# A change to a kernel

A Trainium2 kernel in Tile. Each change is traced through the code before it is run; then its result is given, and at the end why.

## The inputs

The reference program's inputs, by name, type and shape:

~~~text
L0_attn_x: float32 [4, 512, 256]
L0_attn_Wq_down: float32 [256, 48]
L0_attn_q_norm_w: float32 [48]
L0_attn_Wq_up: float32 [48, 2048]
L0_attn_Wq_rope: float32 [256, 1024]
L0_attn_Wkv_down: float32 [256, 64]
L0_attn_kv_norm_w: float32 [64]
L0_attn_Wk_up: float32 [64, 2048]
L0_attn_Wv_up: float32 [64, 2048]
L0_attn_Wk_rope: float32 [256, 1024]
L0_attn_Wout: float32 [2048, 256]
L0_ffn_gate_w: float32 [16, 256]
L0_ffn_W1: float32 [16, 176, 256]
L0_ffn_W2: float32 [16, 256, 176]
L0_ffn_W3: float32 [16, 176, 256]
L0_ffn_Ws1: float32 [352, 256]
L0_ffn_Ws2: float32 [256, 352]
L0_ffn_Ws3: float32 [352, 256]
L0_c: float32 [4, 256]
L0_wmod: float32 [256, 1536]
~~~

## The kernel

This version passes the check below. Parts that the changes do not touch are left out, as marked.

~~~python
from collections import deque
from contextlib import ExitStack
import numpy as np
import concourse.bass as bass
import concourse.tile as tile
from concourse import mybir
from concourse.bass import ts
from concourse.masks import make_identity
from concourse._compat import with_exitstack
F32 = mybir.dt.float32
I32 = mybir.dt.int32
AF = mybir.ActivationFunctionType
ALU = mybir.AluOpType
AX = mybir.AxisListType
PSUM = bass.MemoryType.PSUM
DRAM = bass.MemoryType.DRAM
P = 128
B, S, D = 4, 512, 256
NT = S // P
KD = D // P
H, HD, RD = 16, 128, 64
NPAIR = H // 2
DQ, DKV = 48, 64
E, I = 16, 176
NG, TOPG, TOPK = 4, 2, 4
SH = 2 * I
NB = B * NT
T = B * S
I2 = I - P
NFS = (SH + P - 1) // P
LASTS = SH - (NFS - 1) * P
CAP = T
XS = E * CAP + P
NTILE = (T * TOPK + E * (P - 1)) // P
EARLY = -((E * (P - 1) - (T - S) * TOPK) // P)
ROW = D + 2
NOWHERE = 1 << 20
LN_EPS = 1e-5
# ... lines 39 to 45 stand in the diff
SWAP = [i ^ 1 for i in range(32)]
@with_exitstack
def adaln_block(ctx: ExitStack, tc: tile.TileContext, a: dict):
    nc = tc.nc
    const = ctx.enter_context(tc.tile_pool(name="const", bufs=1))
    ident = const.tile([P, P], F32, name="ident")
    make_identity(nc, ident)
    x = const.tile([P, B * NT, D], F32, name="x")
    gw = const.tile([P, KD, E], F32, name="gw")
    before = const.tile([P, E, E], F32, name="before")
    tri = const.tile([P, P], F32, name="tri")
    ones = const.tile([P, P], F32, name="ones")
    kth = const.tile([P, TOPK, E], F32, name="kth")
    first = const.tile([P, E], F32, name="first")
    number = const.tile([P, 1], F32, name="number")
    dest = const.tile([P, NB, TOPK], I32, name="dest")
    modT = const.tile([P, 4, B], F32, name="modT")
    run = const.tile([P, E], F32, name="run")
    zero = const.tile([1, S], F32, name="zero")
    nc.vector.memset(zero, 0.0)
    half = const.tile([P, 2 * NT], F32, name="half")
    nc.vector.memset(half, -0.5)
    dram = ctx.enter_context(tc.tile_pool(name="dram", bufs=1, space=DRAM))
    xs = dram.tile([XS, ROW], F32, name="xs")
    ys = dram.tile([T * TOPK, D], F32, name="ys")
    modd = dram.tile([B, 4, D], F32, name="modd")
    h2d = dram.tile([B, P, KD, S], F32, name="h2d")
    tabs = [dram.tile([n, 2], I32, name=f"tab{i}") for i, n in enumerate((EARLY, NTILE - EARLY))]
    fill = const.tile([P, ROW], F32, name="fill")
    taken = const.tile([P, E], F32, name="taken")
    psum = ctx.enter_context(tc.tile_pool(name="psum", bufs=2, space=PSUM))
    one = ctx.enter_context(tc.tile_pool(name="one", bufs=1))
    mw0 = ctx.enter_context(tc.tile_pool(name="mw0", bufs=MW[0]))
    x_dram = a["x"].rearrange("b (t p) d -> p (b t) d", p=P)
# ... lines 80 to 109 stand in the diff
            si = s[:, t : t + 2].unsqueeze(3).to_broadcast(shape)
# ... lines 111 to 140 stand in the diff
                nc.tensor.matmul(
# ... lines 142 to 147 stand in the diff
            nc.vector.tensor_scalar(s, s, 1.0, None, ALU.add)
# ... lines 149 to 157 stand in the diff
            ms.rearrange("p t (g e) -> p t g e", g=NG),
# ... lines 159 to 165 stand in the diff
        nc.vector.tensor_copy(upto[:, 0, :], run)
        for t in range(NT):
            nc.vector.tensor_tensor(upto[:, t + 1, :], upto[:, t, :], sel[:, t, :], ALU.add)
        nc.vector.tensor_copy(run, upto[:, NT, :])
        yield
# ... lines 171 to 176 stand in the diff
        )
        nc.vector.tensor_tensor(sel, sel, s, ALU.mult)
        tot = one.tile([P, NT], F32, tag="tot", name=f"tot_{b}")
        nc.vector.tensor_reduce(tot, sel, AX.X, ALU.add)
        rt = one.tile([P, NT], F32, tag="rt", name=f"rt_{b}")
        nc.vector.reciprocal(rt, tot)
# ... lines 183 to 194 stand in the diff
            nc.vector.tensor_tensor(
# ... lines 196 to 226 stand in the diff
        ni = small("ni", E, I32)
        v.tensor_scalar(ni, pn, float(P - 1) if late else 0.0, None, ALU.add)
        v.tensor_scalar(ni, ni, 7, None, ALU.arith_shift_right)
        n = small("n", E)
        v.tensor_copy(n, ni)
        if late:
# ... lines 233 to 238 stand in the diff
        v.tensor_tensor(ends, starts, n, ALU.add)
        done = small("done", E + 1)
        v.memset(done[:, 0:1], 1.0)
# ... lines 242 to 247 stand in the diff
            v.tensor_tensor(starts, starts, taken, ALU.subtract)
        else:
            v.tensor_scalar(taken, starts, -1.0, float(EARLY), ALU.mult, ALU.add)
            v.tensor_scalar(taken, taken, 0.0, None, ALU.max)
            v.tensor_tensor(taken, taken, n, ALU.min)
# ... lines 253 to 258 stand in the diff
        v.tensor_scalar(er[:, 1:2], er[:, 1:2], float(E * CAP), None, ALU.min)
        v.tensor_scalar(er[:, 0:1], er[:, 0:1], float(E - 1), None, ALU.min)
        ei = small("ei", 2, I32)
# ... lines 262 to 269 stand in the diff
        rope = aw.tile([P, 2, S], F32, name="rope")
        wqk = aw.tile([DQ, NPAIR, P], F32, name="wqk")
# ... lines 272 to 297 stand in the diff
            for t, n in ((before, "before"), (tri, "tri"), (ones, "ones"), (kth, "kth"), (first, "first"), (number, "number"), (dest, "dest")):
                nc.sync.dma_start(t, a[n])
            nc.sync.dma_start(fill, a["fill"])
            n = XS // P
# ... lines 302 to 340 stand in the diff
                    nc.tensor.matmul(
                        pq[:, i, :], wq[:, g * NPAIR + i, :], wk[:, g * NPAIR + i, :],
                        start=True, stop=True,
                    )
                nc.vector.tensor_scalar(
# ... lines 346 to 378 stand in the diff
                    nc.tensor.matmul(
# ... lines 380 to 389 stand in the diff
            nc.vector.tensor_scalar(ss[:, 0, :], ss[:, 0, :], 1.0 / DKV, RMS_EPS, ALU.mult, ALU.add)
# ... lines 391 to 420 stand in the diff
                d["qb"][j] = big.tile([P, 2, S], F32, tag="qb", name=f"qb_{b}_{j}")
            w, dst = (wqr, d["qb"][j]) if which == "q" else (wkr, d["kb"][j % 2])
            pp = psum.tile([P, S], F32, tag="proj", name=f"pp{which}_{b}_{j}")
            for k in range(KD):
# ... lines 425 to 447 stand in the diff
                pc, d["qb"][j][:, s, ts(t, P)], d["kb"][j % 2][:, s, :], start=True, stop=True
            )
            nm = tmp.tile([P, 1], F32, tag="nm", name=f"nm_{n}", bufs=4)
            nc.vector.tensor_reduce(nm, pc, AX.X, ALU.max, negate=True)
# ... lines 452 to 461 stand in the diff
            for t in range(NT):
                nc.tensor.transpose(pt[:, ts(t, P)], d["es"][s, t][:, ts(k, P)], ident)
            et = tmp.tile([P, S], F32, tag="et", name=f"et_{b}_{j}_{s}_{k}", bufs=8)
            if vector:
                nc.vector.tensor_copy(et, pt)
            else:
                nc.scalar.copy(et, pt)
            d["et"][s, k] = et
        def values(b, j, ks):
            d = st[b]
            if ks[0] == 0:
                d["cx"] = psum.tile([P, S], F32, tag="proj", name=f"cx_{b}_{j}")
            cx = d["cx"]
            for k in ks:
                for s in range(2):
                    nc.tensor.matmul(
# ... lines 478 to 486 stand in the diff
                d["po"] = [
                    psum.tile([P, 2, D], F32, tag=f"po{t2}", bufs=1, name=f"po_{b}_{t2}")
                    for t2 in range(NT // 2)
                ]
                for po in d["po"]:
                    nc.tensor.matmul(
                        po.rearrange("p t d -> p (t d)"), zero[:, 0:P], zero, start=True, stop=False
                    )
            for t in range(NT):
                nc.tensor.matmul(
# ... lines 497 to 565 stand in the diff
        late = int(i >= EARLY)
        at = i - EARLY * late
        _, (e, r) = nc.values_load_multi_w_load_instructions(
            tabs[late][at : at + 1, :], engines=[mybir.EngineType.SP], min_val=0, max_val=E * CAP,
            skip_runtime_bounds_check_because="both are clamped where they are computed",
        )
        e = nc.s_assert_within(
            e, 0, E - 1, skip_runtime_bounds_check_because="clamped where it is computed"
        )
        pool = mw0 if i % sum(MW) < MW[0] else mw
        we = pool.tile([P, KD * 2 * I + D], F32, tag="we", name=f"we_{i}")
        nc.sync.dma_start(we, a["we"][bass.ds(e, 1)].rearrange("o p n -> p (o n)"))
        wl = pool.tile([I2, D], F32, tag="wl", name=f"wl_{i}")
        nc.sync.dma_start(wl, a["wl"][bass.ds(e, 1)].rearrange("o p n -> p (o n)"))
        xt = pool.tile([P, ROW], F32, tag="xt", name=f"xt_{i}")
        d = nc.sync.dma_start(xt, xs[bass.ds(r, P), :])
        if not late:
            tc.declare_no_dep(d.ins, group="late", reason="the last batch's rows come behind these")
        return xt, we, wl
    def turn(xt, i):
        px = psum.tile([P, KD, P], F32, tag="st", bufs=4, name=f"px_{i}")
        for k in range(KD):
            nc.tensor.transpose(px[:, k, :], xt[:, ts(k, P)], ident)
        xT = mt.tile([P, KD, P], F32, tag="xT", name=f"xT_{i}", bufs=3)
        nc.vector.tensor_copy(xT, px)
        return xT
    def hidden(i, xT, we):
        ph = psum.tile([P, 2 * I], F32, tag="proj", name=f"ph_{i}")
        for k in range(KD):
            nc.tensor.matmul(
                ph, xT[:, k, :], we[:, k * 2 * I : (k + 1) * 2 * I],
                start=(k == 0), stop=(k == KD - 1),
# ... lines 598 to 600 left out
        nc.vector.tensor_tensor(g, g, ph[:, I:], ALU.mult)
        return g
    def back(i, g):
        pg = psum.tile([P, 2, P], F32, tag="st", bufs=4, name=f"pgT_{i}")
        nc.tensor.transpose(pg[:, 0, :], g[:, 0:P], ident)
        nc.tensor.transpose(pg[0:I2, 1, :], g[:, P:], ident)
        gT = mt.tile([P, 2, P], F32, tag="gT", name=f"gT_{i}")
        nc.scalar.copy(gT[:, 0, :], pg[:, 0, :])
        nc.vector.tensor_copy(gT[0:I2, 1, :], pg[0:I2, 1, :])
        return gT
    def output(i, gT, xt, we, wl):
        py = psum.tile([P, D], F32, tag=f"po{i % 2}", bufs=1, name=f"py_{i}")
        nc.tensor.matmul(py, gT[:, 0, :], we[:, KD * 2 * I :], start=True, stop=False)
        nc.tensor.matmul(py, gT[0:I2, 1, :], wl, start=False, stop=True)
        y = mt.tile([P, D], F32, tag="y", name=f"y_{i}", bufs=12)
        nc.scalar.activation(y, py, AF.Copy, scale=xt[:, D : D + 1])
        s = nc.gpsimd.indirect_dma_start(
            out=ys[:, :],
            out_offset=bass.IndirectOffsetOnAxis(ap=xt[:, D + 1 : D + 2].bitcast(I32), axis=0),
            in_=y, in_offset=None, bounds_check=T * TOPK - 1, oob_is_err=False,
        )
        tc.declare_no_dep(s.ins, group="out", reason="each row is written once")
        tc.add_to_no_dep_group("out", s.ins)
    loaded, turned, g = {}, {}, {}
    last = route(B - 1)
    for i in range(-2, NTILE):
        if i + 2 < NTILE:
            loaded[i + 2] = load(i + 2)
            turned[i + 2] = turn(loaded[i + 2][0], i + 2)
        if i >= 0:
            gT = back(i, g.pop(i))
        if 0 <= i + 1 < NTILE:
# ... lines 633 to 644 stand in the diff
    ws2 = mt.tile([P, NFS, D], F32, name="ws2", bufs=1)
    nc.sync.dma_start(ws2[:, 0 : NFS - 1, :], a["ws2"][0 : (NFS - 1) * P, :].rearrange("(f p) d -> p f d", p=P))
    nc.sync.dma_start(ws2[0:LASTS, NFS - 1, :], a["ws2"][(NFS - 1) * P : SH, :])
    gb = mt.tile([P, B, D], F32, name="gb", bufs=1)
    nc.sync.dma_start(gb, modd[:, 3, :].unsqueeze(0).to_broadcast([P, B, D]))
    h2T = {}
    for b in range(B):
        h2T[b] = mt.tile([P, KD, S], F32, name=f"h2_{b}", bufs=1)
        nc.sync.dma_start(h2T[b], h2d[b])
    def combine(t):
        yt = mt.tile([P, TOPK, D], F32, tag="yt", name=f"yt_{t}", bufs=4)
        nc.sync.dma_start(
            yt, ys[t * P * TOPK : (t + 1) * P * TOPK, :].rearrange("(p k) d -> p k d", k=TOPK)
        )
        nc.vector.tensor_tensor(yt[:, 0:2, :], yt[:, 0:2, :], yt[:, 2:4, :], ALU.add)
        nc.gpsimd.tensor_tensor(yt[:, 0, :], yt[:, 0, :], yt[:, 1, :], ALU.add)
        nc.vector.tensor_tensor(yt[:, 0, :], yt[:, 0, :], gb[:, t // NT, :], ALU.mult)
        nc.gpsimd.tensor_tensor(x[:, t, :], x[:, t, :], yt[:, 0, :], ALU.add)
    def shared(b):
        gs = []
        for f in range(NFS):
            m = P if f < NFS - 1 else LASTS
            p = [psum.tile([P, S], F32, tag=("st", "proj")[i], bufs=(4, 2)[i], name=f"ps{i}_{b}_{f}") for i in range(2)]
            for i in range(2):
                for k in range(KD):
                    nc.tensor.matmul(
                        p[i][0:m, :], ws13[:, k, i * SH + f * P : i * SH + f * P + m], h2T[b][:, k, :],
                        start=(k == 0), stop=(k == KD - 1),
                    )
            g = mt.tile([P, S], F32, tag="sg", name=f"sg_{b}_{f}", bufs=6)
            nc.scalar.activation(g[0:m, :], p[0][0:m, :], AF.Silu)
            nc.vector.tensor_tensor(g[0:m, :], g[0:m, :], p[1][0:m, :], ALU.mult)
            gs.append(g)
        for t in range(NT):
            pz = psum.tile([P, D], F32, tag="st", bufs=4, name=f"pz_{b}_{t}")
            for f in range(NFS):
                m = P if f < NFS - 1 else LASTS
                nc.tensor.matmul(
                    pz, gs[f][0:m, ts(t, P)], ws2[0:m, f, :], start=(f == 0), stop=(f == NFS - 1)
                )
            z = mt.tile([P, D], F32, tag="z", name=f"z_{b}_{t}", bufs=4)
            nc.vector.tensor_tensor(z, pz, gb[:, b, :], ALU.mult)
# ... lines 687 to 701 left out
def kernel(**inputs):
# ... lines 703 to 709 left out
    fill = np.zeros((P, ROW), np.float32)
    fill[:, D + 1] = np.full(P, NOWHERE, np.int32).view(np.float32)
    token = np.arange(T, dtype=np.int32).reshape(NB, P).T
    arrays = {
# ... lines 714 to 718 left out
        "kvn": np.tile(v["L0_attn_kv_norm_w"], 2).reshape(P, 1),
# ... lines 720 to 753 left out
~~~

## The check

Each version is built for the chip and then run in the instruction-level simulator with its race detector on. The run must end, and the outputs must be finite and agree with the reference within bounds. A version can fail by a data race, a semaphore race, a deadlock, NaN or inf, wrong values, a read of memory that it has not written, or a refusal by the build. The simulator fills memory that was never written with NaN and refuses most reads of bytes that still belong to an earlier tile. Tile gives a tile its slot at its first write; tiles of one tag take their slots in the order in which the code first writes them, while other ready work may be reordered; a deadlock over slots is found when the kernel is built.

## Change 1, to the kernel above

~~~diff
--- before.py
+++ after.py
@@ -39,7 +39,9 @@
 RMS_EPS = 1e-6
 FLIPS = {1: ((0, 0), (0, 1), (0, 2)), 2: ((0, 3), (1, 0), (1, 1)), 5: ((1, 2), (1, 3))}
 VALUES = {6: (0, 1), 7: (2, 3)}
-ROUTE_AT = (0, 4, 5, 6, 12)
+SCALED_BY_ACT = (3, 4, 6, 7)
+DOWN_IN, ROUTE_IN = (0, 3), (1, 2, 6, 7)
+ROUTE_STEPS = 2
 MW = (3, 7)
 THETA = 10000.0
 SCALE = (HD + RD) ** -0.5
@@ -80,30 +82,35 @@
     out_dram = a["out"].rearrange("b (t p) d -> p (b t) d", p=P)
     def rsqrt(out, var, n):
         nc.gpsimd.tensor_tensor(out, var, half[:, 0:n], ALU.pow)
-    def norm(pool, b, name, tag):
+    def norm(pool, b, name, tag, out):
         st = pool.tile([P, NT, 6], F32, tag="st", name=f"st_{name}")
         mv = pool.tile([P, NT, 2], F32, tag="mv", name=f"mv_{name}")
         for t in range(NT):
             nc.vector.bn_stats(st[:, t, :], x[:, b * NT + t, :])
             nc.vector.bn_aggr(mv[:, t, :], st[:, t, :])
+            yield
         ve = pool.tile([P, NT], F32, tag="ve", name=f"ve_{name}")
         nc.vector.tensor_scalar(ve, mv[:, :, 1], LN_EPS, None, ALU.add)
         rs = pool.tile([P, NT], F32, tag="rs", name=f"rs_{name}")
         rsqrt(rs, ve, NT)
         xn = pool.tile([P, NT, D], F32, tag=tag, name=f"xn_{name}")
+        out.append(xn)
+        yield
         for t in range(NT):
             nc.vector.tensor_scalar(
                 xn[:, t, :], x[:, b * NT + t, :], mv[:, t, 0:1], rs[:, t : t + 1],
                 ALU.subtract, ALU.mult,
             )
-        return xn
+            if t % 2:
+                yield
     routed = {}
     rows = {}
     def spread(b):
         rows[b] = one.tile([P, 3, D], F32, tag="rows", name=f"rows_{b}", bufs=2)
         nc.sync.dma_start(rows[b], modd[b : b + 1, 0:3, :].to_broadcast([P, 3, D]))
-    def rank(name, s, n):
+    def rank(name, s, n, out):
         r = one.tile([P, NT, n], F32, tag="rk", name=f"rk_{name}")
+        out.append(r)
         for t in range(0, NT, 2):
             shape = [P, 2, n, n]
             sj = s[:, t : t + 2].unsqueeze(2).to_broadcast(shape)
@@ -111,30 +118,39 @@
             gr = one.tile(shape, F32, tag="gr", name=f"gr_{name}_{t}")
             eq = one.tile(shape, F32, tag="eq", name=f"eq_{name}_{t}")
             nc.vector.tensor_tensor(gr, sj, si, ALU.is_gt)
+            if n > NG:
+                yield
             nc.vector.tensor_tensor(eq, sj, si, ALU.is_equal)
+            if n > NG:
+                yield
             nc.vector.tensor_tensor(
                 eq, eq, before[:, 0:n, 0:n].unsqueeze(1).to_broadcast(shape), ALU.mult
             )
+            if n > NG:
+                yield
             nc.vector.tensor_tensor(gr, gr, eq, ALU.add)
+            if n > NG:
+                yield
             nc.vector.tensor_reduce(r[:, t : t + 2], gr, AX.X, ALU.add)
-        return r
+            yield
     def route(b):
-        xn = norm(one, b, f"f{b}", "xnf")
+        xn = []
+        yield from norm(one, b, f"f{b}", "xnf", xn)
+        xn = xn[0]
         h2T = one.tile([P, KD, S], F32, tag="h2T", name=f"h2T_{b}")
-        nc.gpsimd.tensor_tensor(
-            xn, xn, rows[b][:, 2, :].unsqueeze(1).to_broadcast([P, NT, D]), ALU.mult
-        )
         for t in range(NT):
+            nc.gpsimd.tensor_tensor(xn[:, t, :], xn[:, t, :], rows[b][:, 2, :], ALU.mult)
             nc.gpsimd.tensor_tensor(xn[:, t, :], xn[:, t, :], rows[b][:, 1, :], ALU.add)
-        yield
+        for _ in range(3):
+            yield
         for k in range(KD):
             pt = psum.tile([P, S], F32, tag="st", bufs=4, name=f"pf_{b}_{k}")
             for t in range(NT):
                 nc.tensor.transpose(pt[:, ts(t, P)], xn[:, t, ts(k, P)], ident)
+            yield
             nc.vector.tensor_copy(h2T[:, k, :], pt)
-            if k == KD - 1:
-                nc.sync.dma_start(h2d[b], h2T)
-            yield
+        nc.sync.dma_start(h2d[b], h2T)
+        yield
         pg = psum.tile([P, NT, E], F32, tag="st", bufs=4, name=f"pgate_{b}")
         for t in range(NT):
             for k in range(KD):
@@ -142,6 +158,7 @@
                     pg[:, t, :], h2T[:, k, ts(t, P)], gw[:, k, :],
                     start=(k == 0), stop=(k == KD - 1),
                 )
+        yield
         s = one.tile([P, NT, E], F32, tag="s", name=f"s_{b}")
         if b < B - 1:
             nc.scalar.activation(s, pg, AF.Exp, scale=-1.0)
@@ -149,9 +166,12 @@
             nc.vector.reciprocal(s, s)
         else:
             nc.scalar.activation(s, pg, AF.Sigmoid)
+        yield
         gs = one.tile([P, NT, NG], F32, tag="gs", name=f"gs_{b}")
         nc.vector.tensor_reduce(gs, s.rearrange("p t (g e) -> p t g e", g=NG), AX.X, ALU.max)
-        gm = rank(f"g{b}", gs, NG)
+        gm = []
+        yield from rank(f"g{b}", gs, NG, gm)
+        gm = gm[0]
         nc.vector.tensor_scalar(gm, gm, float(TOPG), None, ALU.is_lt)
         ms = one.tile([P, NT, E], F32, tag="ms", name=f"ms_{b}")
         nc.vector.tensor_tensor(
@@ -159,7 +179,9 @@
             s.rearrange("p t (g e) -> p t g e", g=NG),
             gm.unsqueeze(3).to_broadcast([P, NT, NG, E // NG]), ALU.mult,
         )
-        r = rank(f"e{b}", ms, E)
+        r = []
+        yield from rank(f"e{b}", ms, E, r)
+        r = r[0]
         sel = one.tile([P, NT, E], F32, tag="sel", name=f"sel_{b}")
         nc.vector.tensor_scalar(sel, r, float(TOPK), None, ALU.is_lt)
         upto = one.tile([P, NT + 1, E], F32, tag="upto", name=f"upto_{b}")
@@ -171,6 +193,7 @@
         pp = psum.tile([P, NT, E], F32, tag="st", bufs=4, name=f"ppos_{b}")
         nc.tensor.matmul(pp, tri, sel, start=True, stop=False)
         nc.tensor.matmul(pp, ones, upto[:, 0:NT, :], start=False, stop=True)
+        yield
         sv = one.tile([P, NT, 2, E], F32, tag="sv", name=f"sv_{b}")
         nc.vector.tensor_tensor(
             sv[:, :, 0, :], pp, first.unsqueeze(1).to_broadcast([P, NT, E]), ALU.add
@@ -183,12 +206,14 @@
         nc.vector.tensor_tensor(
             sv[:, :, 1, :], sel, rt.unsqueeze(2).to_broadcast([P, NT, E]), ALU.mult
         )
+        yield
         shape = [P, NT, TOPK, E]
         eq = one.tile(shape, F32, tag="eq", name=f"eqk_{b}")
         nc.vector.tensor_tensor(
             eq, r.unsqueeze(2).to_broadcast(shape), kth.unsqueeze(1).to_broadcast(shape),
             ALU.is_equal,
         )
+        yield
         sw = one.tile([P, 2, NT, TOPK], F32, tag="sw", name=f"sw_{b}")
         for i in range(2):
             m = one.tile(shape, F32, tag="gr", name=f"mk_{b}_{i}")
@@ -196,31 +221,35 @@
                 m, eq, sv[:, :, i, :].unsqueeze(2).to_broadcast(shape), ALU.mult
             )
             nc.vector.tensor_reduce(sw[:, i], m, AX.X, ALU.add)
+            yield
         si = one.tile([P, NT, TOPK], I32, tag="si", name=f"si_{b}", bufs=2)
         nc.vector.tensor_copy(si, sw[:, 0])
-        routed[b] = xn, sw, si
-    def dispatch(b, t):
-        xn, sw, si = routed[b]
-        h = one.tile([P, TOPK, ROW], F32, tag="hr", name=f"hr_{b}_{t}", bufs=2)
-        nc.vector.tensor_copy(
-            h[:, :, 0:D], xn[:, t, :].unsqueeze(1).to_broadcast([P, TOPK, D])
-        )
-        nc.vector.tensor_copy(h[:, :, D], sw[:, 1, t, :])
-        nc.vector.tensor_copy(h[:, :, D + 1].bitcast(I32), dest[:, b * NT + t, :])
-        for k in range(TOPK):
-            i = nc.gpsimd.indirect_dma_start(
-                out=xs[:, :],
-                out_offset=bass.IndirectOffsetOnAxis(ap=si[:, t, k : k + 1], axis=0),
-                in_=h[:, k, :], in_offset=None, bounds_check=XS - 1, oob_is_err=False,
+        for t in range(NT):
+            h = one.tile([P, TOPK, ROW], F32, tag="hr", name=f"hr_{b}_{t}", bufs=2)
+            nc.vector.tensor_copy(
+                h[:, :, 0:D], xn[:, t, :].unsqueeze(1).to_broadcast([P, TOPK, D])
             )
-            tc.declare_no_dep(i.ins, group="scatter", reason="each row is written once")
-            tc.add_to_no_dep_group("scatter", i.ins)
-            if b == B - 1:
-                tc.add_to_no_dep_group("late", i.ins)
+            nc.vector.tensor_copy(h[:, :, D], sw[:, 1, t, :])
+            nc.vector.tensor_copy(h[:, :, D + 1].bitcast(I32), dest[:, b * NT + t, :])
+            for k in range(TOPK):
+                i = nc.gpsimd.indirect_dma_start(
+                    out=xs[:, :],
+                    out_offset=bass.IndirectOffsetOnAxis(ap=si[:, t, k : k + 1], axis=0),
+                    in_=h[:, k, :], in_offset=None, bounds_check=XS - 1, oob_is_err=False,
+                )
+                tc.declare_no_dep(i.ins, group="scatter", reason="each row is written once")
+                tc.add_to_no_dep_group("scatter", i.ins)
+                if b == B - 1:
+                    tc.add_to_no_dep_group("late", i.ins)
+            for _ in range(3):
+                yield
+        if b >= B - 2:
+            yield from schedule(b - B + 2)
     def schedule(late):
         n_tiles = NTILE - EARLY if late else EARLY
         pn = psum.tile([P, E], F32, tag="st", bufs=4, name=f"pn_{late}")
         nc.tensor.matmul(pn, ones, run, start=True, stop=True)
+        yield
         def small(name, w, dt=F32):
             return one.tile([P, w], dt, tag=f"sch_{name}", name=f"{name}_{late}")
         v = nc.vector
@@ -233,6 +262,7 @@
             v.tensor_tensor(n, n, taken, ALU.subtract)
         m = one.tile([P, E, E], F32, tag="gr", name=f"m_{late}")
         v.tensor_tensor(m, before, n.unsqueeze(1).to_broadcast([P, E, E]), ALU.mult)
+        yield
         starts = small("starts", E)
         v.tensor_reduce(starts, m, AX.X, ALU.add)
         ends = small("ends", E)
@@ -242,6 +272,7 @@
         v.tensor_scalar(done[:, 1:], ends, number, None, ALU.is_le)
         er = small("er", 2)
         v.tensor_reduce(er[:, 0:1], done[:, 1:], AX.X, ALU.add)
+        yield
         its = small("its", E)
         v.tensor_tensor(its, done[:, 0:E], done[:, 1:], ALU.subtract)
         if late:
@@ -253,6 +284,7 @@
         v.tensor_tensor(its, its, starts, ALU.mult)
         past = small("past", 1)
         v.tensor_reduce(past, its, AX.X, ALU.add)
+        yield
         v.tensor_tensor(past, number, past, ALU.subtract)
         v.tensor_scalar(past, past, float(P), None, ALU.mult)
         v.scalar_tensor_tensor(er[:, 1:2], er[:, 0:1], float(CAP), past, ALU.mult, ALU.add)
@@ -262,8 +294,13 @@
         v.tensor_copy(ei, er)
         nc.sync.dma_start(tabs[late], ei[0:n_tiles, :])
     order = ExitStack()
+    order.enter_context(
+        tc.manual_schedule(engines={getattr(mybir.EngineType, e) for e in ("PE", "DVE", "Activation", "SP")})
+    )
     with ExitStack() as actx:
         aw = actx.enter_context(tc.tile_pool(name="aw", bufs=1))
+        big = actx.enter_context(tc.tile_pool(name="big", bufs=2))
+        tmp = actx.enter_context(tc.tile_pool(name="tmp", bufs=2))
         wdown = aw.tile([P, KD, DKV + DQ], F32, name="wdown")
         wqr = aw.tile([P, KD, H * RD], F32, name="wqr")
         wkr = aw.tile([P, KD, H * RD], F32, name="wkr")
@@ -272,26 +309,36 @@
         wvo = aw.tile([P, NPAIR, D], F32, name="wvo")
         qn = aw.tile([DQ, 1], F32, name="qn")
         kvn = aw.tile([P, 1], F32, name="kvn")
-        with tc.tile_pool(name="setup", bufs=1) as sp:
-            cT = sp.tile([P, KD, B], F32, name="cT")
-            wmod = sp.tile([P, KD, 6 * D], F32, name="wmod")
-            wq = sp.tile([P, H, DQ], F32, name="wq")
-            wk = sp.tile([P, H, DKV], F32, name="wk")
-            wv = sp.tile([P, H, DKV], F32, name="wv")
-            wo = sp.tile([P, H, D], F32, name="wo")
-            nc.sync.dma_start(cT, a["cT"].rearrange("(k p) b -> p k b", p=P))
-            nc.sync.dma_start(x[:, 0:NT, :], x_dram[:, 0:NT, :])
-            nc.scalar.dma_start(wmod, a["wmod"].rearrange("(k p) n -> p k n", p=P))
-            nc.sync.dma_start(wdown, a["wdown"].rearrange("(k p) n -> p k n", p=P))
-            nc.sync.dma_start(qn, a["qn"])
-            nc.sync.dma_start(kvn, a["kvn"])
-            nc.scalar.dma_start(wq, a["wqT"].rearrange("(h p) r -> p h r", p=P))
-            nc.scalar.dma_start(wk, a["wkT"].rearrange("(h p) r -> p h r", p=P))
-            nc.sync.dma_start(wqr, a["wqr"].rearrange("(k p) n -> p k n", p=P))
-            nc.sync.dma_start(wkr, a["wkr"].rearrange("(k p) n -> p k n", p=P))
-            nc.sync.dma_start(rope, a["rope"])
-            nc.scalar.dma_start(wv, a["wvT"].rearrange("(h p) r -> p h r", p=P))
-            nc.scalar.dma_start(wo, a["wo"].rearrange("(h p) d -> p h d", p=P))
+        cT = aw.tile([P, KD, B], F32, name="cT")
+        sc = aw.tile([P, KD, B], F32, name="sc")
+        wm = a["wmod"].rearrange("(k p) n -> p k n", p=P)
+        wmod = [one.tile([P, KD, 2 * D], F32, tag="xnf", name="wmod0")]
+        wq = one.tile([P, H, DQ], F32, tag="h2T", name="wq")
+        wk = big.tile([P, H, DKV], F32, tag="qb", name="wk")
+        wv = [tmp.tile([P, H // 2, DKV], F32, tag="e", name=f"wv{i}", bufs=12) for i in range(2)]
+        wo = [tmp.tile([P, 2, D], F32, tag="et", name=f"wo{i}", bufs=8) for i in range(NPAIR)]
+        nc.sync.dma_start(cT, a["cT"].rearrange("(k p) b -> p k b", p=P))
+        nc.sync.dma_start(x[:, 0:NT, :], x_dram[:, 0:NT, :])
+        nc.sync.dma_start(wmod[0], wm[:, :, 0 : 2 * D])
+        nc.sync.dma_start(wdown, a["wdown"].rearrange("(k p) n -> p k n", p=P))
+        nc.sync.dma_start(kvn, a["kvn"])
+        nc.sync.dma_start(qn, a["qn"])
+        nc.sync.dma_start(wqr, a["wqr"].rearrange("(k p) n -> p k n", p=P))
+        nc.sync.dma_start(wq, a["wqT"].rearrange("(h p) r -> p h r", p=P))
+        nc.sync.dma_start(wk, a["wkT"].rearrange("(h p) r -> p h r", p=P))
+        nc.sync.dma_start(rope, a["rope"])
+        nc.sync.dma_start(wkr, a["wkr"].rearrange("(k p) n -> p k n", p=P))
+        wvT = a["wvT"].rearrange("(h p) r -> p h r", p=P)
+        woT = a["wo"].rearrange("(h p) d -> p h d", p=P)
+        for i in range(2):
+            nc.sync.dma_start(wv[i], wvT[:, ts(i, H // 2), :])
+        for i in range(NPAIR):
+            nc.sync.dma_start(wo[i], woT[:, ts(i, 2), :])
+        nc.vector.memset(run, 0.0)
+        def rest():
+            for i in range(2):
+                wmod.append(big.tile([P, KD, 2 * D], F32, tag=f"kb{i}", name=f"wmod{i + 1}"))
+                nc.sync.dma_start(wmod[-1], wm[:, :, (2 + 2 * i) * D : (4 + 2 * i) * D])
             for b in range(1, B):
                 nc.sync.dma_start(x[:, ts(b, NT), :], x_dram[:, ts(b, NT), :])
             nc.sync.dma_start(gw, a["gw"].rearrange("(k p) n -> p k n", p=P))
@@ -302,39 +349,19 @@
             xsv = xs.rearrange("(p n) c -> p n c", p=P)
             for i in range(0, n, 32):
                 m = min(32, n - i)
-                nc.sync.dma_start(xsv[:, i : i + m, :], fill.unsqueeze(1).to_broadcast([P, m, ROW]))
-            nc.vector.memset(run, 0.0)
-            sc = sp.tile([P, KD, B], F32, name="sc")
+                nc.gpsimd.dma_start(xsv[:, i : i + m, :], fill.unsqueeze(1).to_broadcast([P, m, ROW]))
+        def modulate():
             nc.scalar.activation(sc, cT, AF.Silu)
             pm = psum.tile([P, 4, B], F32, tag="st", bufs=4, name="pm")
             for m in range(4):
                 for k in range(KD):
                     nc.tensor.matmul(
-                        pm[:, m, :], wmod[:, k, ts(m, P)], sc[:, k, :],
+                        pm[:, m, :], wmod[0][:, k, ts(m, P)], sc[:, k, :],
                         start=(k == 0), stop=(k == KD - 1),
                     )
             nc.vector.tensor_copy(modT, pm)
             nc.vector.tensor_scalar(modT[:, 2:4, :], modT[:, 2:4, :], 1.0, None, ALU.add)
-            def gate_floor(g, sign):
-                nc.vector.tensor_scalar(sign, g, 0.0, 2.0, ALU.is_ge, ALU.mult)
-                nc.vector.tensor_scalar(sign, sign, -1.0, None, ALU.add)
-                nc.vector.tensor_tensor(g, g, sign, ALU.mult)
-                nc.vector.scalar_tensor_tensor(g, g, 0.25, sign, ALU.max, ALU.mult)
-            mod = sp.tile([B, 4, D], F32, name="mod")
-            for i in range(2):
-                pg = psum.tile([B, 2, D], F32, tag="proj", name=f"pg_{i}")
-                for k in range(KD):
-                    nc.tensor.matmul(
-                        pg.rearrange("b i d -> b (i d)"), sc[:, k, :],
-                        wmod[:, k, (2 + 2 * i) * D : (4 + 2 * i) * D],
-                        start=(k == 0), stop=(k == KD - 1),
-                    )
-                nc.vector.tensor_copy(mod[:, 2 * i : 2 * i + 2, :], pg)
-            nc.vector.tensor_scalar(mod[:, 2], mod[:, 2], 1.0, None, ALU.add)
-            for i in (0, 3):
-                sgn = sp.tile([B, D], F32, tag="sgn", name=f"sgn_{i}")
-                gate_floor(mod[:, i], sgn)
-            nc.sync.dma_start(modd, mod)
+        def absorb():
             for g in range(2):
                 pq = psum.tile([DQ, NPAIR, DKV], F32, tag="st", bufs=4, name=f"pwqk_{g}")
                 for i in range(NPAIR):
@@ -346,33 +373,56 @@
                     wqk[:, ts(g, NPAIR // 2), :].rearrange("p j (i r) -> p (j i) r", i=2),
                     pq, qn, SCALE, ALU.mult, ALU.mult,
                 )
-            nc.gpsimd.tensor_scalar(wqr, wqr, SCALE, None, ALU.mult)
+        def gates():
             for g in range(NPAIR // 2):
-                pv = psum.tile([P, 2, D], F32, tag="proj", name=f"pwvo_{g}")
+                pv = psum.tile([P, 2, D], F32, tag="st", bufs=4, name=f"pwvo_{g}")
                 for i in range(2):
                     for s in range(2):
                         h = 4 * g + 2 * i + s
                         nc.tensor.matmul(
-                            pv[s * 64 : (s + 1) * 64, i, :], wv[:, h, :], wo[:, h, :],
-                            start=True, stop=True,
+                            pv[s * 64 : (s + 1) * 64, i, :], wv[h // NPAIR][:, h % NPAIR, :],
+                            wo[h // 2][:, h % 2, :], start=True, stop=True,
                         )
+                yield
                 nc.vector.tensor_scalar(wvo[:, ts(g, 2), :], pv, kvn, None, ALU.mult)
-        big = actx.enter_context(tc.tile_pool(name="big", bufs=2))
-        tmp = actx.enter_context(tc.tile_pool(name="tmp", bufs=2))
+            mod = tmp.tile([B, 4, D], F32, name="mod", bufs=1)
+            for i in range(2):
+                pg = psum.tile([B, 2, D], F32, tag="st", bufs=4, name=f"pg_{i}")
+                for k in range(KD):
+                    nc.tensor.matmul(
+                        pg.rearrange("b i d -> b (i d)"), sc[:, k, :], wmod[1 + i][:, k, :],
+                        start=(k == 0), stop=(k == KD - 1),
+                    )
+                yield
+                nc.vector.tensor_copy(mod[:, 2 * i : 2 * i + 2, :], pg)
+            nc.vector.tensor_scalar(mod[:, 2], mod[:, 2], 1.0, None, ALU.add)
+            for i in (0, 3):
+                yield
+                g = mod[:, i]
+                sign = tmp.tile([B, D], F32, tag="sign", name=f"sign_{i}", bufs=1)
+                nc.vector.tensor_scalar(sign, g, 0.0, 2.0, ALU.is_ge, ALU.mult)
+                nc.vector.tensor_scalar(sign, sign, -1.0, None, ALU.add)
+                nc.vector.tensor_tensor(g, g, sign, ALU.mult)
+                nc.vector.scalar_tensor_tensor(g, g, 0.25, sign, ALU.max, ALU.mult)
+            nc.sync.dma_start(modd, mod)
         st = {}
         def down(b):
             hT = big.tile([P, KD, S], F32, tag="hT", name=f"hT_{b}")
-            xn = norm(one, b, f"a{b}", "xna")
-            yield
+            kb = [big.tile([P, 2, S], F32, tag=f"kb{i}", name=f"kb{i}_{b}") for i in range(2)]
+            d = st[b] = dict(hT=hT, kb=kb, qb={}, e={}, et={}, ctxT={})
+            xn = []
+            yield from norm(one, b, f"a{b}", "xna", xn)
+            xn = xn[0]
             for k in range(KD):
                 pt = psum.tile([P, S], F32, tag="st", bufs=4, name=f"pt_{b}_{k}")
                 for t in range(NT):
                     nc.tensor.transpose(pt[:, ts(t, P)], xn[:, t, ts(k, P)], ident)
+                yield
                 nc.vector.tensor_scalar(
                     hT[:, k, :], pt, modT[:, 2 + k, b : b + 1], modT[:, k, b : b + 1],
                     ALU.mult, ALU.add,
                 )
-                yield
+            yield
             pd = psum.tile([P, NT, DKV + DQ], F32, tag="st", bufs=4, name=f"pd_{b}")
             for t in range(NT):
                 for k in range(KD):
@@ -380,10 +430,12 @@
                         pd[:, t, :], hT[:, k, ts(t, P)], wdown[:, k, :],
                         start=(k == 0), stop=(k == KD - 1),
                     )
+            yield
             cr = one.tile([P, NT, DKV + DQ], F32, tag="cr", name=f"cr_{b}")
             nc.scalar.copy(cr, pd)
             sq = one.tile([P, NT, DKV + DQ], F32, tag="sq", name=f"sq_{b}")
             nc.vector.tensor_tensor(sq, cr, cr, ALU.mult)
+            yield
             ss = one.tile([P, 2, NT], F32, tag="ss", name=f"ss_{b}")
             nc.vector.tensor_reduce(ss[:, 0, :], sq[:, :, 0:DKV], AX.X, ALU.add)
             nc.vector.tensor_reduce(ss[:, 1, :], sq[:, :, DKV:], AX.X, ALU.add)
@@ -391,30 +443,32 @@
             nc.vector.tensor_scalar(ss[:, 1, :], ss[:, 1, :], 1.0 / DQ, RMS_EPS, ALU.mult, ALU.add)
             rr = one.tile([P, 2, NT], F32, tag="rr", name=f"rr_{b}")
             rsqrt(rr.rearrange("p c t -> p (c t)"), ss.rearrange("p c t -> p (c t)"), 2 * NT)
-            ckv = big.tile([P, NT, 2, DKV], F32, tag="ckv", name=f"ckv_{b}")
+            yield
+            ckv = d["ckv"] = big.tile([P, NT, 2, DKV], F32, tag="ckv", name=f"ckv_{b}")
             rk = rr[:, 0, :].unsqueeze(2).to_broadcast([P, NT, DKV])
             for i in range(2):
                 nc.vector.tensor_tensor(ckv[:, :, i, :], cr[:, :, 0:DKV], rk, ALU.mult)
+            yield
+            pk = psum.tile([P, S], F32, tag="st", bufs=4, name=f"pk_{b}")
+            for t in range(NT):
+                nc.tensor.transpose(pk[:, ts(t, P)], ckv[:, t].rearrange("p i r -> p (i r)"), ident)
             cq = one.tile([P, NT, DQ], F32, tag="cq", name=f"cq_{b}")
             nc.vector.tensor_tensor(
                 cq, cr[:, :, DKV:], rr[:, 1, :].unsqueeze(2).to_broadcast([P, NT, DQ]), ALU.mult
             )
             yield
-            pk = psum.tile([P, S], F32, tag="st", bufs=4, name=f"pk_{b}")
-            for t in range(NT):
-                nc.tensor.transpose(pk[:, ts(t, P)], ckv[:, t].rearrange("p i r -> p (i r)"), ident)
-            kb = [big.tile([P, 2, S], F32, tag=f"kb{i}", name=f"kb{i}_{b}") for i in range(2)]
-            for i in range(2):
-                for s in range(2):
-                    r = slice(s * 64, s * 64 + 64)
-                    nc.vector.tensor_scalar(kb[i][r, s, :], pk[r, :], kvn[r, :], None, ALU.mult)
-            yield
             pc = psum.tile([DQ, S], F32, tag="st", bufs=4, name=f"pc_{b}")
             for t in range(NT):
                 nc.tensor.transpose(pc[:, ts(t, P)], cq[:, t, :], ident)
-            cqT = big.tile([DQ, S], F32, tag="cqT", name=f"cqT_{b}")
+            for s in range(2):
+                r = slice(s * 64, s * 64 + 64)
+                nc.vector.tensor_scalar(kb[0][r, s, :], pk[r, :], kvn[r, :], None, ALU.mult)
+            yield
+            for s in range(2):
+                r = slice(s * 64, s * 64 + 64)
+                nc.scalar.activation(kb[1][r, s, :], pk[r, :], AF.Copy, scale=kvn[r, :])
+            cqT = d["cqT"] = big.tile([DQ, S], F32, tag="cqT", name=f"cqT_{b}")
             nc.scalar.copy(cqT, pc)
-            st[b] = dict(hT=hT, ckv=ckv, kb=kb, cqT=cqT, qb={}, e={}, et={}, ctxT={})
         def turned(b, j, which):
             d = st[b]
             if which == "q":
@@ -425,23 +479,28 @@
                 nc.tensor.matmul(
                     pp, w[:, k, ts(j, P)], d["hT"][:, k, :], start=(k == 0), stop=(k == KD - 1)
                 )
-            t1 = tmp.tile([P, S], F32, tag="t1", name=f"t1{which}_{b}_{j}")
-            t2 = tmp.tile([P, S], F32, tag="t2", name=f"t2{which}_{b}_{j}", bufs=1)
-            nc.vector.tensor_tensor(t1, pp, rope[:, 0, :], ALU.mult)
-            nc.vector.tensor_tensor(t2, pp, rope[:, 1, :], ALU.mult)
-            t3 = tmp.tile([P, S], F32, tag="t3", name=f"t3{which}_{b}_{j}", bufs=1)
-            nc.vector.stream_shuffle(t3, t2, SWAP)
-            nc.gpsimd.tensor_tensor(dst[0:64, 1, :], t1[0:64, :], t3[0:64, :], ALU.add)
-            nc.gpsimd.tensor_tensor(dst[64:128, 0, :], t1[64:128, :], t3[64:128, :], ALU.add)
+            def after():
+                t1 = tmp.tile([P, S], F32, tag="t1", name=f"t1{which}_{b}_{j}")
+                t2 = tmp.tile([P, S], F32, tag="t2", name=f"t2{which}_{b}_{j}", bufs=1)
+                nc.vector.tensor_tensor(t2, pp, rope[:, 1, :], ALU.mult)
+                t3 = tmp.tile([P, S], F32, tag="t3", name=f"t3{which}_{b}_{j}", bufs=1)
+                nc.vector.tensor_tensor(t1, pp, rope[:, 0, :], ALU.mult)
+                nc.vector.stream_shuffle(t3, t2, SWAP)
+                nc.gpsimd.tensor_tensor(dst[0:64, 1, :], t1[0:64, :], t3[0:64, :], ALU.add)
+                nc.gpsimd.tensor_tensor(dst[64:128, 0, :], t1[64:128, :], t3[64:128, :], ALU.add)
+            return after
         def absorbed(b, j):
             d = st[b]
             qb = d["qb"][j]
             pa = psum.tile([P, S], F32, tag="proj", name=f"pa_{b}_{j}")
             nc.tensor.matmul(pa, wqk[:, j, :], d["cqT"], start=True, stop=True)
-            nc.scalar.copy(qb[0:64, 0, :], pa[0:64, :])
-            nc.scalar.copy(qb[64:128, 1, :], pa[64:128, :])
-        def scores(b, j, s, t):
+            def after():
+                nc.scalar.copy(qb[0:64, 0, :], pa[0:64, :])
+                nc.scalar.copy(qb[64:128, 1, :], pa[64:128, :])
+            return after
+        def scores(b, j, slot):
             d = st[b]
+            s, t = divmod(slot, NT)
             n = f"{b}_{j}_{s}_{t}"
             pc = psum.tile([P, S], F32, tag="st", bufs=4, name=f"psc_{n}")
             nc.tensor.matmul(
@@ -452,10 +511,15 @@
             e = tmp.tile([P, S], F32, tag="e", name=f"e_{n}", bufs=12)
             den = tmp.tile([P, 1], F32, tag="den", name=f"den_{n}", bufs=4)
             nc.scalar.activation(e, pc, AF.Exp, bias=nm, accum_out=den)
-            rd = tmp.tile([P, 1], F32, tag="rd", name=f"rd_{n}", bufs=4)
-            nc.vector.reciprocal(rd, den)
-            nc.vector.tensor_scalar(e, e, rd, None, ALU.mult)
             d["e"][s, t] = e
+            def after():
+                rd = tmp.tile([P, 1], F32, tag="rd", name=f"rd_{n}", bufs=4)
+                nc.vector.reciprocal(rd, den)
+                if slot in SCALED_BY_ACT:
+                    nc.scalar.activation(e, e, AF.Copy, scale=rd)
+                else:
+                    nc.vector.tensor_scalar(e, e, rd, None, ALU.mult)
+            return after
         def flip(b, j, s, k, vector=False):
             d = st[b]
             pt = psum.tile([P, S], F32, tag="st", bufs=4, name=f"ptr_{b}_{j}_{s}_{k}")
@@ -478,9 +542,11 @@
                         cx[s * 64 : s * 64 + 64, :], d["ckv"][:, k, 0, :], d["et"][s, k],
                         start=(k == 0), stop=(k == NT - 1),
                     )
-            if ks[-1] == NT - 1:
-                d["ctxT"][j] = big.tile([P, S], F32, tag="ctxT", name=f"ctxT_{b}_{j}")
-                nc.vector.tensor_copy(d["ctxT"][j], cx)
+            def after():
+                if ks[-1] == NT - 1:
+                    d["ctxT"][j] = big.tile([P, S], F32, tag="ctxT", name=f"ctxT_{b}_{j}")
+                    nc.scalar.copy(d["ctxT"][j], cx)
+            return after
         def project(b, j):
             d = st[b]
             if j == 0:
@@ -497,69 +563,92 @@
                     d["po"][t // 2][:, t % 2, :], d["ctxT"][j][:, ts(t, P)], wvo[:, j, :],
                     start=False, stop=(j == NPAIR - 1 and t % 2 == 1),
                 )
-            if j == NPAIR - 1:
-                for t2 in range(NT // 2):
-                    o = one.tile([P, 2, D], F32, tag="o", name=f"o_{b}_{t2}", bufs=2)
-                    nc.vector.tensor_tensor(
-                        o, d["po"][t2], rows[b][:, 0, :].unsqueeze(1).to_broadcast([P, 2, D]), ALU.mult
-                    )
-                    xs = x[:, b * NT + 2 * t2 : b * NT + 2 * t2 + 2, :]
-                    nc.gpsimd.tensor_tensor(xs, xs, o, ALU.add)
-        def extra(b, j, slot):
-            if (j, slot) == (6, 0):
-                spread(b)
-            if b > 0:
-                if (j, slot) == (1, 1):
-                    steps["route"] = route(b - 1)
-                if (j, slot) in ((1, 1), (2, 1), (2, 2), (3, 1), (4, 1)):
-                    next(steps["route"], None)
-                if (j, slot) == (5, 1) and b == B - 1:
-                    schedule(0)
-                for t, at in enumerate(((5, 0), (5, 7), (6, 1), (6, 7))):
-                    if at == (j, slot):
-                        dispatch(b - 1, t)
-            if b + 1 < B:
-                if (j, slot) == (1, 2):
-                    steps["down"] = down(b + 1)
-                if slot == 2 and 1 <= j <= 6:
-                    next(steps["down"], None)
-        steps = {}
-        for _ in down(0):
+            def after():
+                if j == NPAIR - 1:
+                    for t2 in range(NT // 2):
+                        o = one.tile([P, 2, D], F32, tag="o", name=f"o_{b}_{t2}", bufs=2)
+                        nc.vector.tensor_tensor(
+                            o, d["po"][t2], rows[b][:, 0, :].unsqueeze(1).to_broadcast([P, 2, D]), ALU.mult
+                        )
+                        xs = x[:, b * NT + 2 * t2 : b * NT + 2 * t2 + 2, :]
+                        nc.gpsimd.tensor_tensor(xs, xs, o, ALU.add)
+            return after
+        steps = {"down": deque(), "route": deque()}
+        def step(kind):
+            q = steps[kind]
+            while q:
+                try:
+                    next(q[0])
+                    return
+                except StopIteration:
+                    q.popleft()
+        def step_all(kind):
+            while steps[kind]:
+                step(kind)
+        first_down = down(0)
+        for _ in range(7):
+            next(first_down)
+        modulate()
+        nc.gpsimd.tensor_scalar(wqr, wqr, SCALE, None, ALU.mult)
+        for _ in range(4):
+            next(first_down)
+        turned(0, 0, "q")()
+        absorb()
+        turned_k = turned(0, 0, "k")
+        for _ in first_down:
             pass
-        turned(0, 0, "q")
-        turned(0, 0, "k")
-        absorbed(0, 0)
+        turned_k()
+        absorbed(0, 0)()
+        rest()
+        steps["route"].append(gates())
         pairs = [(b, j) for b in range(B) for j in range(NPAIR)]
+        then_do = []
         for g, (b, j) in enumerate(pairs):
             prev = pairs[g - 1] if g else None
             then = pairs[g + 1] if g + 1 < len(pairs) else None
             for slot in range(2 * NT):
-                scores(b, j, slot // NT, slot % NT)
+                if (j, slot) == (0, 0) and b + 1 < B:
+                    steps["down"].append(down(b + 1))
+                if (j, slot) == (1, 1) and b:
+                    steps["route"].append(route(b - 1))
+                if (j, slot) == (6, 0):
+                    spread(b)
+                todo, then_do = then_do, [scores(b, j, slot)]
+                for f in todo:
+                    f()
                 if slot == 0 and g > 1:
-                    project(*pairs[g - 2])
+                    then_do.append(project(*pairs[g - 2]))
                 if prev is not None:
                     for s, k in FLIPS.get(slot, ()):
                         flip(*prev, s, k)
                     if slot in VALUES:
-                        values(*prev, VALUES[slot])
+                        then_do.append(values(*prev, VALUES[slot]))
                 if then is not None:
                     if slot == 3:
-                        turned(*then, "q")
+                        then_do.append(turned(*then, "q"))
                     if slot == 4:
-                        turned(*then, "k")
+                        then_do.append(turned(*then, "k"))
                     if slot == 5:
-                        absorbed(*then)
-                extra(b, j, slot)
+                        then_do.append(absorbed(*then))
+                if slot in DOWN_IN or j == 0:
+                    step("down" if steps["down"] else "route")
+                elif slot in ROUTE_IN:
+                    step("route")
+            if j == NPAIR - 2:
+                step_all("down")
             st[b]["es"] = st[b].pop("e")
             st[b]["e"] = {}
         prev = pairs[-1]
-        project(*pairs[-2])
+        for f in then_do:
+            f()
+        step_all("route")
+        project(*pairs[-2])()
         for k in range(NT):
             for s in range(2):
                 flip(*prev, s, k, s == 1)
             if k % 2:
-                values(*prev, (k - 1, k))
-        project(*prev)
+                values(*prev, (k - 1, k))()
+        project(*prev)()
     mw = ctx.enter_context(tc.tile_pool(name="mw", bufs=MW[1]))
     mt = ctx.enter_context(tc.tile_pool(name="mt", bufs=2))
     def load(i):
@@ -633,12 +722,9 @@
             g[i + 1] = hidden(i + 1, turned.pop(i + 1), loaded[i + 1][1])
         if i >= 0:
             output(i, gT, *loaded.pop(i))
-        if i in ROUTE_AT:
-            next(last, None)
-        if i - ROUTE_AT[-1] in (1, 3, 5, 7):
-            dispatch(B - 1, (i - ROUTE_AT[-1]) // 2)
-        if i == ROUTE_AT[-1] + 1:
-            schedule(1)
+        if i >= 0:
+            for _ in range(ROUTE_STEPS):
+                next(last, None)
     order.close()
     ws13 = mt.tile([P, KD, 2 * SH], F32, name="ws13", bufs=1)
     nc.sync.dma_start(ws13, a["ws13"].rearrange("(k p) n -> p k n", p=P))
~~~

### Trace

1. The hunks, in order.
   - Constants: `ROUTE_AT` is replaced by `SCALED_BY_ACT`, `DOWN_IN, ROUTE_IN = (0, 3), (1, 2, 6, 7)` and `ROUTE_STEPS`.
   - `norm`, `rank`, `route` and `schedule` become generators with more yields. `dispatch` is folded into `route`.
   - `order` now enters `tc.manual_schedule` for PE, DVE, Activation and SP.
   - The `setup` pool goes. `wmod[0]` takes tag `xnf`, `wq` takes `h2T`, `wk` takes `qb` (2 bufs), two `wv` tiles take `e` (12), eight `wo` tiles take `et` (8), and `wmod[1..2]` take `kb0`/`kb1`.
   - The setup code splits into `rest`, `modulate`, `absorb` and the generator `gates`, whose PSUM tiles use tag `st` (4 banks).
   - `down` has more yields; `st[b]` is created at its start.
   - `turned`, `absorbed`, `scores`, `values` and `project` return `after` closures, run one slot later.
   - The main loop uses two deques. The expert loop steps `last` twice per trip.

2. Data order in the prologue. `down(0)` yields 4 times for statistics, once after `xn`, and twice in the scaling loop, so seven `next` calls end at the last norm yield. `modulate()` then writes `modT`, and only later does the `tensor_scalar` with `modT[:, 2 + k, b : b + 1]` run. `wq` and `wk` are DMA'd before `absorb()`. The first reads all follow their writes.

3. Prologue slots. `wk` holds one of two `qb` slots and `qb_0_0` takes the other. `absorb()` ends the use of `wk` before `qb_0_1` is written from slot 4 of pair (0, 0). `pp` for k and `pa` are at most two `proj` banks together. This part closes.

4. Do the `gates` products reach their readers? `spread(0)` at (6, 0) reads `modd`, and `project(0, 0)` at j=2, slot 0 reads `wvo[:, 0, :]`. `gates` yields 4 + 2 + 2 = 8 times and ends on its ninth step. At four steps per pair from j=1, it writes `wvo[:, 0:2]` at j=1 slot 2 and `modd` at j=3 slot 1. Both precede their readers in the code.

5. The `proj` banks in the loop: q at slot 3 is read at slot 4, k at 4 is read at 5, `pa` at 5 is read at 6, and `cx` runs from 6 to slot 0 of the next pair. Inside a slot `todo` runs before the new allocations, so at most two are live. `po0`/`po1` of batch b are read by the closure at (b+1, 1) slot 1, before `project(b+1, 0)` at j=2. Both close.

6. The borrowed `et` slots. `wo = [tmp.tile([P, 2, D], F32, tag="et", name=f"wo{i}", bufs=8) for i in range(NPAIR)]` makes 8 tiles for 8 slots, all written by the prologue DMAs. Their only readers are the `gates` matmuls with `wo[h // 2]`: group g reads `wo[2g]` and `wo[2g + 1]`. So when does `gates` first run, compared with the first `et` write?
   - `steps["route"].append(gates())` comes before the loop, but in pair (0, 0) the branch `if slot in DOWN_IN or j == 0:` calls `step("down" if steps["down"] else "route")`. `down(1)` was appended at slot 0.
   - `down(1)` has 16 yields: 7 in the norm, 2 after transposes, then 7 more. Eight slots use eight of them. The queue is never empty in j=0, so `gates` gets no step.
   - At (0, 1) slot 0, 0 is in `DOWN_IN`: again `down`.
   - At (0, 1) slot 1, `ROUTE_IN` gives `gates` its first step, but at the bottom of the slot.

7. The same slot 1 of pair (0, 1), above that step: `for s, k in FLIPS.get(slot, ())` with `1: ((0, 0), (0, 1), (0, 2))`. Three calls of `flip` each take an `st` bank for `pt`, transpose on PE, and then do `nc.scalar.copy(et, pt)` into a tile of tag `et`. The first of these needs an `et` slot while `wo0` to `wo7` hold all eight. It must wait for the release of `wo0`, which waits for the `pwvo_0` matmuls, written later in the code.

8. Can PE still reach the `pwvo_0` matmuls ahead of the blocked copies? That depends on free `st` banks.
   - The eighth step of `down(1)`, at (0, 0) slot 7, transposes into `pt_1_0` and yields.
   - The ninth, at (0, 1) slot 0, reads `pt_1_0`, transposes into `pt_1_1`, and yields. Its reader is the next `down` step, at slot 3.
   - At slot 1, `psc` for (0, 1, 1) takes a bank and is freed by its max and exp, which come before the `et` copies on ACT. Its `e` tile fits: 8 of pair 0, 2 `wv` and 2 new ones make 12.
   - The three flips then hold three banks, and `pt_1_1` holds the fourth.
   - `pv = psum.tile([P, 2, D], F32, tag="st", bufs=4, name=f"pwvo_{g}")` is the fifth live tile.

9. Is there another way for a bank to come free? The three flip banks are freed only by the ACT copies, which wait for `wo0`, hence for `pwvo_0`. `pt_1_1` is freed by a DVE `tensor_scalar` coded at slot 3. Under `manual_schedule` DVE is taken in code order, so the `tensor_reduce` of slot 2 comes first; it needs the slot 2 score matmul, which PE has behind `pwvo_0`. All paths return to `pwvo_0`, which waits for a bank. The cycle is closed.

10. If one bank were free, would it dissolve? `pwvo_0` would release `wo0` and `wo1` only, two slots for three flips of slot 1. The third copy would still wait for `pwvo_1`, written after slot 2's flips. The shortage does not depend on a near miss.

11. The other places, briefly. `kb[1]` scaled on ACT with `scale=kvn[r, :]` uses a per-partition operand, which the Trainium skill allows for an ACTIVATE. ACT reading `pk` while DVE reads it is a same-bank pair, which Tile orders. The scatter and late no-dependency groups keep their calls. `wmod[1..2]` in `kb0`/`kb1` are read by `gates` at j=2, before `kb0_1` is written at j=4. None of these is met before step 9.

12. Weighing: the slot cycle of steps 6 to 9 rests on counts in the printed lines, and it holds on every run that follows the order given to the engines. It is met when slots are assigned, at the build, before any value could be wrong. The remaining doubt is how strictly the manual schedule holds the code order, though the `et` shortage precedes `gates` in code in any case. The forecast is a deadlock over slots.

Verdict before the run: it deadlocks (chance of passing: 6 in 100).

### Result

The version was refused by the build.

~~~text
ValueError: Not enough space for pool "tmp" with 53.375 kb per partition, max_allocated=0 in MemoryType.SB. There was 49.78125 kb per partition left
  Pool allocated at kernel.py:303
  line 837, in kernel: adaln_block(tc, aps)
~~~

## Trying a fix

The message gives `tmp` 53.375 kb where 49.78125 kb is left. The code recounts it: 12 `e` and 8 `et` tiles take 40 kb, `t1`, `t2`, `t3` take 8, `nm`, `den`, `rd` take 0.375, `mod` takes 4 and `sign` 1. The line that opens `mod` in `tmp` sets it off. A repair must find 3.59375 kb. `h2T` in `one` is 4 kb, idle between `absorb()` and `route(0)`, and `gates` ends in between, so `mod` fits there. Behind the message stand steps 6 to 10 of the trace: the `wo` tiles hold every `et` slot when the first `flip` writes, and `wv` likewise crowds `e` at slot 2. All four `pwvo` groups must precede (0, 1) slot 1, so `gates` needs four steps within pair (0, 0).

~~~diff
--- before.py
+++ after.py
@@ -386,5 +386,5 @@
                 yield
                 nc.vector.tensor_scalar(wvo[:, ts(g, 2), :], pv, kvn, None, ALU.mult)
-            mod = tmp.tile([B, 4, D], F32, name="mod", bufs=1)
+            mod = one.tile([B, 4, D], F32, tag="h2T", name="mod")
             for i in range(2):
                 pg = psum.tile([B, 2, D], F32, tag="st", bufs=4, name=f"pg_{i}")
@@ -634,4 +634,6 @@
                     step("down" if steps["down"] else "route")
                 elif slot in ROUTE_IN:
+                    step("route")
+                if g == 0 and slot % 2:
                     step("route")
             if j == NPAIR - 2:
~~~

`tmp` falls to 49.375 kb, 0.40625 under the room, and `one` does not grow. The `pwvo` matmuls now stand at slots 1, 3, 5 and 7 of pair (0, 0), before any `flip`. At (0, 1) slot 1, `pwvo_3` and `pt_1_1` hold two `st` banks; two remain for scores and flips, whose readers need no later matmul. The risk is a fault elsewhere in this large change that the build refusal hid. Chance of passing: 77 in 100.

The patched version passed the check.

The run confirms that the patched version fits and passes the check; it was not run on a chip. The move of `mod` cures the refusal. The added `step("route")` was not tested alone, so the deadlock stays unproven. "All four `pwvo` groups must precede (0, 1) slot 1" is too strong: its three flips reach `wo2`, which calls for at most the first two groups by then; slot 2's flips call for the third and slot 5's for the fourth. The 1 kb `sign` could borrow `eq`.

## Why change 1 failed

The rule comes from the message: a pool must fit in what remains when it opens. Four rows still reserve their bytes on every partition, so `mod` and `sign` cost as much as full tiles.

Before the change `mod` and `sgn` lived in the `setup` pool, which closed before `big` and `tmp` opened. The change put both into a pool that stays open through all of attention.

On a chip. The build refuses this version, so no program exists and nothing reaches a chip.

The trace in hindsight. No step added up SBUF. Step 1 lists the borrowed tags but omits that `mod` and `sign` became new tags of `tmp`, and step 6 checks only the count of `et` slots. Step 12's forecast of a deadlock over slots therefore named a fault that the build did not report.

The sum can be formed. The printed tiles of `const`, `one`, `mw0`, `aw` and `big` come to about 158.1 KiB. The Trainium skill's SBUF page gives about 208 usable, which leaves about 49.9, already below 53.375.

The deadlock of steps 6 to 10 was not run, because the build stopped at the pool. Its counts recheck: 16 yields in `down`, 8 in `gates`, eight `et` slots held by `wo`. The patched version does not have that order: its `pwvo` matmuls stand in slots 1, 3, 5 and 7 of the first pair, before any `flip`. Its pass fits the suspicion but does not confirm it.

To carry over. When a change deletes a short-lived pool and moves its tiles into long-lived ones, separate tiles that borrow an existing tag from those that open a new one. Add the new ones up in bytes, with any growth of a borrowed tag whose new tile is its largest and with the pool's other tags, against the space left when that pool opens.
